# A change to a kernel

A Trainium2 kernel in Tile for eight cores. Each change is traced through the code before it is run; then its result is given, and at the end why.

## The inputs

From the reference program:

~~~python
kernel_name = 'mk_recurrent_d1_jaxref_r2_4894c2'
_drawn_inputs = setup_float32
def setup_float32(seed: int=0):
    np.random.seed(seed)
    _w = jnp.asarray
    def _L0_attn_setup():
        import jax, jax.numpy as jnp
        import numpy as np
        LN_EPS = 1e-05
        key = jax.random.key(0)
        ks = jax.random.split(key, 5)
        B, S, E, H = (4, 512, 512, 16)
        sd = E ** (-0.5)
        return {'x': jax.random.normal(ks[0], (B, S, E), jnp.float32), 'Wq': jax.random.normal(ks[1], (E, E), jnp.float32) * sd, 'Wk': jax.random.normal(ks[2], (E, E), jnp.float32) * sd, 'Wv': jax.random.normal(ks[3], (E, E), jnp.float32) * sd, 'bias_table': jax.random.normal(ks[4], (2 * S - 1, H), jnp.float32) * 0.02, 'ln_gamma': jnp.ones((E,), jnp.float32), 'ln_beta': jnp.zeros((E,), jnp.float32)}
    _L0_attn_in = _L0_attn_setup()
    def _L0_ffn_setup():
        import jax, jax.numpy as jnp
        import numpy as np
        import math
        BETA = 0.9
        THRESHOLD = 1.0
        NUM_STEPS = 5
        ALPHA = 2.0
        @jax.custom_vjp
        def spike_fn(u):
            return (u > 0).astype(u.dtype)
        def _spike_fwd(u):
            return (spike_fn(u), u)
        def _spike_bwd(u, g):
            s = jnp.pi / 2.0 * ALPHA * u
            return (g * (ALPHA / 2.0) / (1.0 + s * s),)
        spike_fn.defvjp(_spike_fwd, _spike_bwd)
        key = jax.random.key(0)
        k1, k2, k3 = jax.random.split(key, 3)
        n_embd = 512
        x = jax.random.normal(k1, (4, 1024, n_embd), dtype=jnp.float32)
        W_fc = jax.random.normal(k2, (4 * n_embd, n_embd), dtype=jnp.float32) / math.sqrt(n_embd)
        W_proj = jax.random.normal(k3, (n_embd, 4 * n_embd), dtype=jnp.float32) / math.sqrt(4 * n_embd)
        return {'x': x, 'W_fc': W_fc, 'W_proj': W_proj}
    _L0_ffn_in = _L0_ffn_setup()
    _d = {'L0_attn_x': _L0_attn_in['x'], 'L0_attn_Wq': _L0_attn_in['Wq'], 'L0_attn_Wk': _L0_attn_in['Wk'], 'L0_attn_Wv': _L0_attn_in['Wv'], 'L0_attn_bias_table': _L0_attn_in['bias_table'], 'L0_attn_ln_gamma': _L0_attn_in['ln_gamma'], 'L0_attn_ln_beta': _L0_attn_in['ln_beta'], 'L0_ffn_W_fc': _L0_ffn_in['W_fc'], 'L0_ffn_W_proj': _L0_ffn_in['W_proj']}
    _x0 = _d['L0_attn_x']
    _d['L0_attn_x'] = jax.random.normal(jax.random.fold_in(jax.random.key(0), 1), (8, 1024, 512), dtype=_x0.dtype)
    del _x0
    return _d
def setup_float32(seed=0):
    import zlib
    import numpy as np
    out = dict(_drawn_inputs(seed))
    spreads = {'L0_attn_ln_gamma': (1.0, 0.2), 'L0_attn_ln_beta': (0.0, 0.1)}
    factors = {'L0_attn_Wq': 6.036, 'L0_attn_Wk': 5.863}
    for name, (base, spread) in spreads.items():
        noise = np.random.default_rng([zlib.crc32(name.encode()), seed]).standard_normal(out[name].shape)
        drawn = base * np.exp(spread * noise) if base else spread * noise
        out[name] = jnp.asarray(drawn.astype(out[name].dtype))
    for name, factor in factors.items():
        out[name] = (out[name] * factor).astype(out[name].dtype)
    return out
def setup_inputs():
    return {k: jnp.asarray(v).astype(jnp.bfloat16) for k, v in setup_float32(0).items()}
~~~

## The kernel

This version passes the check below.

~~~python
import contextlib
from collections import deque
import numpy as np
import concourse.bass as bass
import concourse.tile as tile
from concourse import mybir
from concourse.masks import make_identity
BF = mybir.dt.bfloat16
F32 = mybir.dt.float32
I32 = mybir.dt.int32
U16 = mybir.dt.uint16
AF = mybir.ActivationFunctionType
ALU = mybir.AluOpType
PSUM = bass.MemoryType.PSUM
DRAM = bass.MemoryType.DRAM
S, E, H, D, F = 1024, 512, 16, 32, 2048
NB, EK, FT = 8, 4, 16
SCALE = E ** -0.5
LN_EPS = 1e-5
SHIFT = 4.0
SUM_LO, SUM_HI = 1e-30, 1e30
XW = 1152
TABW = 1280
ENGINES = [getattr(mybir.EngineType, e) for e in ("PE", "DVE", "Activation", "Pool", "SP")]
MESH = ("core_a", "core_b", "hbm")
def input_shard_spec():
    return {
        "L0_attn_x": (MESH, None, None),
        "L0_attn_Wq": (("core_a", "core_b"), "hbm"),
        "L0_attn_Wk": (("core_a", "core_b"), "hbm"),
        "L0_attn_Wv": (("core_a", "core_b"), "hbm"),
        "L0_ffn_W_fc": (MESH, None),
        "L0_ffn_W_proj": (None, MESH),
    }
def _spike_count(y):
    mem = np.float32(0.0)
    count = 0
    for _ in range(5):
        reset = np.float32(1.0) if mem - np.float32(1.0) > 0 else np.float32(0.0)
        mem = np.float32(np.float32(np.float32(0.9) * mem) + y) - reset
        count += int(mem - np.float32(1.0) > 0)
    return count
def _spike_thresholds():
    found = []
    for k in range(1, 6):
        lo, hi = np.float32(0.0), np.float32(2.0)
        while np.nextafter(lo, hi) < hi:
            mid = np.float32((lo + hi) / np.float32(2.0))
            if _spike_count(mid) >= k:
                hi = mid
            else:
                lo = mid
        found.append(float(lo))
    return found
def kernel(tc, ins, outs):
    nc = tc.nc
    out = outs[0]
    x_in = ins["L0_attn_x"]
    groups = [list(range(8))]
    thresholds = _spike_thresholds()
    levels = [(k / 5.0) / (1.0 + np.exp(-k / 5.0)) for k in range(1, 6)]
    with contextlib.ExitStack() as stack:
        pool = lambda name, bufs, **kw: stack.enter_context(tc.tile_pool(name=name, bufs=bufs, **kw))
        const = pool("const", 1)
        small = pool("small", 8)
        work = pool("work", 2)
        ppool = pool("p", 26)
        xtoep = pool("xtoep", 2)
        gat = pool("gat", 2)
        dram = pool("dram", 1, space=DRAM)
        sc_pool = pool("sc", 3, space=PSUM)
        misc_pool = pool("misc", 2, space=PSUM)
        def misc(shape, dt=F32):
            return misc_pool.tile(shape, dt, name="misc", tag="misc")
        x_sb = const.tile([128, NB, E], BF, name="x_sb")
        wsh = ppool.tile([128, 3, 256], BF, name="wsh", tag="p")
        for i, nm in enumerate("kqv"):
            nc.scalar.dma_start(out=wsh[:, i, :], in_=ins["L0_attn_W" + nm][:, :])
        for t in range(0, NB, 2):
            nc.sync.dma_start(out=x_sb[:, t:t + 2, :], in_=x_in[0, t * 128:(t + 2) * 128, :].rearrange("(a p) c -> p a c", p=128))
        tab = work.tile([128, 8, H], BF, name="tab", tag="tab", bufs=1)
        rows = 2 * 512 - 1
        nc.sync.dma_start(out=tab[:, 0:7, :], in_=ins["L0_attn_bias_table"][0:896, :].rearrange("(a p) h -> p a h", p=128))
        nc.sync.dma_start(out=tab[0:127, 7, :], in_=ins["L0_attn_bias_table"][896:rows, :])
        fsh = ppool.tile([128, 2, 512], BF, name="fsh", tag="p")
        nc.sync.dma_start(out=fsh[:], in_=ins["L0_ffn_W_fc"][:, :].rearrange("(i p) c -> p i c", p=128))
        psh = ppool.tile([128, 4, 256], BF, name="psh", tag="p")
        nc.sync.dma_start(out=psh[:], in_=ins["L0_ffn_W_proj"][:, :].rearrange("(a p) c -> p a c", p=128))
        gamma = const.tile([128, E], BF, name="gamma")
        beta = const.tile([128, E], BF, name="beta")
        for t, nm in ((gamma, "gamma"), (beta, "beta")):
            nc.sync.dma_start(out=t[:], in_=ins["L0_attn_ln_" + nm][:].unsqueeze(0).broadcast_to([128, E]))
        head = tc.manual_schedule(engines={mybir.EngineType.PE, mybir.EngineType.DVE, mybir.EngineType.Activation})
        head.__enter__()
        ident = const.tile([128, 128], BF, name="ident")
        make_identity(nc, ident[:])
        nexpo = const.tile([128, 1], F32, name="nexpo")
        nc.gpsimd.memset(nexpo[:], -0.5)
        flip = const.tile([128, 128], BF, name="flip")
        negone = const.tile([128, 128], BF, name="negone")
        nc.vector.memset(negone[:], -1.0 / D)
        blk = const.tile([128, 128], BF, name="blk")
        nc.vector.memset(blk[:], 0.0)
        for j in range(4):
            nc.vector.memset(blk[32 * j:32 * j + 32, 32 * j:32 * j + 32], 1.0)
        onecol = const.tile([128, 1], BF, name="onecol")
        nc.vector.memset(onecol[:], 1.0)
        def gather(dst, src):
            with tc.collective(replica_groups=groups, shared_outs=[dst[:]], sems=1) as cc:
                (recv,) = cc.sems
                inc = cc.remote_dma_broadcast_einops(dst[:], src, remote_sem=recv, repeat="R p f -> S p R f")
                cc.wait_inc(recv, inc, acquire=[dst[:]])
        wq_all = gat.tile([128, 8, 768], BF, name="wq_all", tag="big")
        wmine = ppool.tile([128, 3, 2, 128], BF, name="wmine", tag="p")
        ps = misc([128, 3, 2, 128], BF)
        for i in range(3):
            for j in range(2):
                nc.tensor.transpose(ps[:, i, j, :], wsh[:, i, j * 128:(j + 1) * 128], ident[:])
        nc.scalar.copy(wmine[:], ps[:])
        gather(wq_all, wmine[:].rearrange("p i j c -> p (i j c)"))
        wview = wq_all[:].rearrange("p (a b) (i j c) -> p a b i j c", b=2, i=3, j=2)
        def wqkv(nm, g, e):
            return wview[:, g, e // 2, "kqv".index(nm), e % 2, :]
        xnT = const.tile([128, EK, S], BF, name="xnT")
        o_bias = const.tile([128, NB, E], BF, name="o_bias")
        xnR = o_bias[:].rearrange("p (e a) c -> p e (a c)", e=EK)
        def moments(src):
            st = small.tile([128, 6], F32, name="st", tag="st")
            nc.vector.bn_stats(st[:], src)
            return st
        def rescale(st):
            mv = small.tile([128, 2], F32, name="mv", tag="mv")
            nc.vector.bn_aggr(mv[:], st[:])
            rstd = small.tile([128, 1], F32, name="rstd", tag="rstd")
            nc.vector.tensor_scalar(rstd[:], mv[:, 1:2], LN_EPS, None, op0=ALU.add)
            nc.gpsimd.tensor_tensor(rstd[:], rstd[:], nexpo[:], op=ALU.pow)
            return mv, rstd
        def norm_in(t, mv, rstd):
            xn = work.tile([128, E], BF, name="xn", tag="xn")
            nc.vector.tensor_scalar(xn[:], x_sb[:, t, :], mv[:, 0:1], rstd[:], op0=ALU.subtract, op1=ALU.mult)
            cols = slice(t * 128, t * 128 + 128)
            ps = sc_pool.tile([128, EK, 128], F32, name="xr", tag="sc")
            for e in range(EK):
                nc.tensor.matmul(ps[:, e, :], xn[:, e * 128:(e + 1) * 128], flip[:], start=e == 0, stop=e == EK - 1)
            nc.scalar.copy(xnR[:, :, cols], ps[:])
            ps = misc([128, EK, 128], BF)
            for e in range(EK):
                nc.tensor.transpose(ps[:, e, :], xn[:, e * 128:(e + 1) * 128], ident[:])
            nc.scalar.copy(xnT[:, :, cols], ps[:])
        st, sc_in = {}, {}
        for t in range(NB + 2):
            if t < NB:
                st[t] = moments(x_sb[:, t, :])
            if t == 0:
                nc.vector.tensor_copy(flip[:], ident[:, ::-1])
            if 0 <= t - 1 < NB:
                sc_in[t - 1] = rescale(st[t - 1])
            if t >= 2:
                norm_in(t - 2, *sc_in[t - 2])
        head.__exit__(None, None, None)
        order = tc.manual_schedule(engines={mybir.EngineType.PE})
        order.__enter__()
        kT = const.tile([128, 4, S], BF, name="kT")
        qT = const.tile([128, 4, S], BF, name="qT")
        kvar = const.tile([128, 4], F32, name="kvar")
        SH = {}
        def proj_k(g):
            ssb = small.tile([128, 2], BF, name="ssb", tag="ssb")
            ss = small.tile([128, 2], F32, name="ss", tag="ss")
            for c in range(2):
                yield 1.05
                ps = misc([128, 512])
                for e in range(EK):
                    nc.tensor.matmul(ps[:], wqkv("k", g, e), xnR[:, e, c * 512:(c + 1) * 512], start=e == 0, stop=e == EK - 1)
                kc = kT[:, g, c * 512:(c + 1) * 512]
                nc.vector.tensor_copy(kc, ps[:])
                junk = work.tile([128, 512], BF, name="qsq", tag="qsq")
                if g == 0:
                    nc.scalar.activation(junk[:], ps[:], AF.Square, accum_out=ss[:, c:c + 1])
                else:
                    nc.vector.scalar_tensor_tensor(junk[:], kc, 1.0, kc, op0=ALU.mult, op1=ALU.mult, accum_out=ss[:, c:c + 1])
                nc.vector.tensor_copy(ssb[:, c:c + 1], ss[:, c:c + 1])
            yield 0.1
            ps = misc([128, 1])
            for c in range(2):
                nc.tensor.matmul(ps[:], blk[:], ssb[:, c:c + 1], start=c == 0, stop=c == 1)
            nc.vector.tensor_scalar(kvar[:, g:g + 1], ps[:], SHIFT * SHIFT / (D * S), None, op0=ALU.mult)
        def proj_q(g, hf):
            yield 0.0
            yield 1.05
            cols = slice(hf * 512, hf * 512 + 512)
            ps = misc([128, 512])
            for e in range(EK):
                nc.tensor.matmul(ps[:], wqkv("q", g, e), xnT[:, e, cols], start=e == 0, stop=e == EK - 1)
            nc.vector.tensor_copy(qT[:, g, cols], ps[:])
            qsq = work.tile([128, 512], BF, name="qsq", tag="qsq")
            if g == 0 and hf == 0:
                nc.scalar.activation(qsq[:], ps[:], AF.Square)
            else:
                nc.vector.tensor_tensor(qsq[:], qT[:, g, cols], qT[:, g, cols], op=ALU.mult)
            yield 0.27
            ps2 = misc([128, 512])
            nc.tensor.matmul(ps2[:], blk[:], qsq[:], start=True, stop=True)
            sh = work.tile([128, 512], U16, name="shift", tag="shift", bufs=5)
            SH[(g, hf)] = sh[:].bitcast(BF)
            msq = work.tile([128, 512], BF, name="msq", tag="msq", bufs=1)
            nc.vector.tensor_scalar(msq[:], ps2[:], kvar[:, g:g + 1], None, op0=ALU.mult)
            half = work.tile([128, 512], U16, name="half", tag="half", bufs=1)
            nc.vector.tensor_scalar(half[:], msq[:].bitcast(U16), 1, None, op0=ALU.logical_shift_right)
            nc.vector.tensor_scalar(sh[:], half[:], float(0x1FBD), None, op0=ALU.add)
        V1 = const.tile([128, NB, H, 34], BF, name="V1")
        nc.gpsimd.memset(V1[:, :, :, 32:33], 1.0)
        def proj_v(tb):
            yield 1.05
            ps = misc([128, 512])
            for e in range(EK):
                nc.tensor.matmul(ps[:].rearrange("p (a c) -> p a c", a=4), xnR[:, e, tb * 128:(tb + 1) * 128],
                                 wview[:, :, e // 2, 2, e % 2, :], start=e == 0, stop=e == EK - 1)
            nc.vector.tensor_copy(V1[:, tb, :, 0:32], ps[:].rearrange("p (h d) -> p h d", d=32))
        VP = []
        def prefix_v():
            yield 0.0
            Vp = gat.tile([128, NB - 1, E], BF, name="Vp", tag="big")
            VP.append(Vp)
            acc = ppool.tile([128, E], F32, name="vacc", tag="p")
            for i in range(7):
                v = V1[:, i, :, 0:32]
                av = acc[:].rearrange("p (h d) -> p h d", d=32)
                if i == 0:
                    nc.gpsimd.tensor_copy(av, v)
                else:
                    nc.gpsimd.tensor_tensor(av, av, v, op=ALU.add)
                nc.gpsimd.tensor_copy(Vp[:, i, :], acc[:])
        tabd = dram.tile([H, TABW], BF, name="tabd")
        def table():
            yield 0.6
            ps = misc([128, 8, 128], BF)
            for a in range(8):
                n = 128 if a < 7 else 127
                nc.tensor.transpose(ps[0:H, a, 0:n], tab[0:n, a, :], ident[0:n, 0:n])
            tabT = work.tile([H, TABW], BF, name="tabT", tag="tabT", bufs=1)
            flat = ps[0:H].rearrange("p a c -> p (a c)")
            nc.vector.tensor_copy(tabT[:, 0:rows], flat[:, 0:rows])
            nc.vector.tensor_copy(tabT[:, rows:TABW], flat[:, rows - 1:rows].broadcast_to([H, TABW - rows]))
            nc.sync.dma_start(out=tabd[:], in_=tabT[:])
        wfcT = const.tile([128, 8, EK * 256], BF, name="wfcT")
        wpT = const.tile([128, 8, 2 * E], BF, name="wpT")
        def share_fc():
            yield 1.0
            mine = ppool.tile([128, EK, 2, 128], BF, name="fmine", tag="p")
            for i in range(2):
                ps = misc([128, EK, 128], BF)
                for e in range(EK):
                    nc.tensor.transpose(ps[:, e, :], fsh[:, i, e * 128:(e + 1) * 128], ident[:])
                nc.vector.tensor_copy(mine[:, :, i, :], ps[:])
            gather(wfcT, mine[:].rearrange("p e i c -> p (e i c)"))
        def share_proj():
            yield 1.0
            mine = ppool.tile([128, 2, 4, 128], BF, name="pmine", tag="p")
            for i in range(2):
                ps = misc([128, 4, 128], BF)
                for a in range(4):
                    nc.tensor.transpose(ps[:, a, :], psh[:, a, i * 128:(i + 1) * 128], ident[:])
                nc.vector.tensor_copy(mine[:, i, :, :], ps[:])
            gather(wpT, mine[:].rearrange("p i a c -> p (i a c)"))
        o_sb = const.tile([128, NB, E], BF, name="o_sb")
        started = set()
        CHUNKS = [(0, 4), (4, 2), (6, 2)]
        def heads_of(t, pr, sb0, nsb, npr=1):
            return t[:, sb0:sb0 + nsb, pr * 64:(pr + npr) * 64]
        def bias_pair(pr):
            ps = None
            for jj in range(2):
                h = pr * 2 + jj
                xt = xtoep.tile([128, XW], BF, name="xt", tag="xt")
                src = bass.AP(tabd.tensor, tabd.offset + h * TABW, [[1, 128], [1, XW]])
                nc.sync.dma_start(out=xt[:], in_=src)
                yield 0.9
                if jj == 0:
                    ps = misc([128, NB, 2, 32])
                for dd in range(0, -8, -1):
                    nb = NB + dd
                    nc.tensor.matmul(ps[:, 0:nb, jj, :], xt[:, (dd + 7) * 128:(dd + 8) * 128], V1[:, -dd:NB, h, 0:32],
                                     start=dd == 0, stop=False)
                nc.tensor.matmul(ps[:, 1:NB, jj, :], xt[:, 1024:1152], VP[0][:, :, h * 32:h * 32 + 32], start=False, stop=True)
            nc.vector.tensor_copy(o_bias[:, :, pr * 64:pr * 64 + 64], ps[:].rearrange("p s j d -> p s (j d)"))
            started.add(pr)
            for c, (sb0, nsb) in enumerate(CHUNKS):
                if (pr, c) in started:
                    ov = heads_of(o_sb, pr, sb0, nsb)
                    nc.gpsimd.tensor_tensor(ov, ov, heads_of(o_bias, pr, sb0, nsb), op=ALU.add)
        P = {}
        def burst(c, g, b):
            sb0, nsb = CHUNKS[c]
            hf, w, n = sb0 // 4, nsb * 128, 4 // nsb
            off = sb0 * 128 - hf * 512
            pp = [ppool.tile([128, 2, 512], BF, name="p", tag="p") for _ in range(2)]
            sc = [sc_pool.tile([128, 2, 512], F32, name="sc", tag="sc") for _ in range(2)]
            for i in range(n):
                tb = b * n + i
                P[(c, g, tb)] = [(p, i * w) for p in pp]
                for j in range(4):
                    r = slice(32 * j, 32 * j + 32)
                    nc.tensor.matmul(sc[j // 2][:, j % 2, i * w:(i + 1) * w], kT[r, g, tb * 128:(tb + 1) * 128],
                                     qT[r, g, sb0 * 128:sb0 * 128 + w], start=i == 0, stop=False, tile_position=(32 * j, 0))
            for i in range(n):
                for j in range(4):
                    r = slice(32 * j, 32 * j + 32)
                    nc.tensor.matmul(sc[j // 2][:, j % 2, i * w:(i + 1) * w], negone[r, :], SH[(g, hf)][r, off:off + w],
                                     start=False, stop=i == n - 1, tile_position=(32 * j, 0))
            for i in range(2):
                nc.scalar.activation(pp[i][:], sc[i][:], AF.Exp, scale=SCALE)
        rsum = const.tile([128, H, NB], F32, name="rsum")
        def pv(c, g, part, parts):
            sb0, nsb = CHUNKS[c]
            nh = 4 // parts
            h0 = g * 4 + part * nh
            ps = None
            for jj in range(nh):
                if jj * nsb % 4 == 0:
                    yield 0.85
                if ps is None:
                    ps = misc([128, nh, nsb, 33])
                j = part * nh + jj
                for sb in range(nsb):
                    for tb in range(NB):
                        p, o = P[(c, g, tb)][j // 2]
                        nc.tensor.matmul(ps[:, jj, sb, :], p[:, j % 2, o + sb * 128:o + (sb + 1) * 128], V1[:, tb, g * 4 + j, 0:33],
                                         start=tb == 0, stop=tb == NB - 1)
            rs = rsum[:, h0:h0 + nh, sb0:sb0 + nsb]
            nc.vector.tensor_copy(rs, ps[:, :, :, 32])
            rcp = small.tile([128, nh, nsb], F32, name="rcp", tag="rcp")
            nc.vector.reciprocal(rcp[:], rs)
            rb = rcp[:].unsqueeze(3).broadcast_to([128, nh, nsb, 32])
            prs = list(range(h0 // 2, (h0 + nh) // 2))
            ov = heads_of(o_sb, prs[0], sb0, nsb, len(prs)).rearrange("p s (j d) -> p j s d", j=nh)
            if all(pr in started for pr in prs):
                bv = heads_of(o_bias, prs[0], sb0, nsb, len(prs)).rearrange("p s (j d) -> p j s d", j=nh)
                tmp = work.tile([128, nh, nsb, 32], F32, name="tmp", tag="tmp")
                nc.vector.tensor_tensor(tmp[:], ps[:, :, :, 0:32], rb, op=ALU.mult)
                nc.gpsimd.tensor_tensor(ov, bv, tmp[:], op=ALU.add)
            else:
                assert not any(pr in started for pr in prs)
                nc.vector.tensor_tensor(ov, ps[:, :, :, 0:32], rb, op=ALU.mult)
            for pr in prs:
                started.add((pr, c))
        hT = {}
        def fc(hf, ft, late=False):
            yield 1.05
            if ft % 2 == 0:
                hT[(hf, ft // 2)] = ppool.tile([128, 2, 512], BF, name="hT", tag="p")
            ps = misc([128, 512])
            for e in range(EK):
                nc.tensor.matmul(ps[:], wfcT[:, ft // 2, e * 256 + (ft % 2) * 128:e * 256 + (ft % 2) * 128 + 128],
                                 xnT[:, e, hf * 512:hf * 512 + 512], start=e == 0, stop=e == EK - 1)
            u = work.tile([128, 512], BF, name="u", tag="u")
            dst = hT[(hf, ft // 2)][:, ft % 2, :]
            if late:
                nc.scalar.activation(u[:], ps[:], AF.Relu)
                eng = nc.vector if ft % 2 else nc.gpsimd
                eng.tensor_tensor(dst, u[:], u[:], op=ALU.mult)
            else:
                nc.vector.tensor_scalar(u[:], ps[:], 0.0, None, op0=ALU.max)
                nc.gpsimd.tensor_tensor(dst, u[:], u[:], op=ALU.mult)
        G = {}
        def proj(hf, tt):
            ps = None
            for ft in range(FT):
                if ft % 4 == 0:
                    yield 1.05
                if ps is None:
                    ps = misc([128, 512])
                nc.tensor.matmul(ps[:], hT[(hf, ft // 2)][:, ft % 2, tt * 128:(tt + 1) * 128],
                                 wpT[:, ft // 2, (ft % 2) * E:(ft % 2 + 1) * E], start=ft == 0, stop=ft == FT - 1)
            y = ppool.tile([128, 512], F32, name="y", tag="p")
            nc.scalar.copy(y[:], ps[:])
            gt = work.tile([128, E], BF, name="g", tag="g", bufs=4)
            G[hf * 4 + tt] = gt
            nc.vector.tensor_scalar(gt[:], y[:], thresholds[0], float(levels[0]), op0=ALU.is_gt, op1=ALU.mult)
            for k in range(1, 5):
                lv = work.tile([128, 512], BF, name="lv", tag="lv")
                nc.vector.tensor_scalar(lv[:], y[:], thresholds[k], float(levels[k]), op0=ALU.is_gt, op1=ALU.mult)
                nc.vector.tensor_tensor(gt[:], gt[:], lv[:], op=ALU.max)
            waiting.append(hf * 4 + tt)
            finish_waiting()
        def finish(sb):
            mv, rstd = rescale(moments(o_sb[:, sb, :]))
            z = work.tile([128, E], BF, name="z", tag="z")
            nc.vector.tensor_scalar(z[:], o_sb[:, sb, :], mv[:, 0:1], rstd[:], op0=ALU.subtract, op1=ALU.mult)
            nc.vector.tensor_tensor(z[:], z[:], gamma[:], op=ALU.mult)
            nc.vector.tensor_tensor(z[:], z[:], beta[:], op=ALU.add)
            fin = gat.tile([128, E], BF, name="fin", tag="fin")
            every = gat.tile([128, 8, E], BF, name="every", tag="big")
            nc.vector.tensor_tensor(z[:], z[:], G[sb][:], op=ALU.mult)
            nc.vector.tensor_tensor(fin[:], z[:], x_sb[:, sb, :], op=ALU.add)
            gather(every, fin[:])
            nc.sync.dma_start(out=out[:, sb * 128:(sb + 1) * 128, :].rearrange("r p e -> p r e"), in_=every[:])
        def check_sums(c):
            sb0, nsb = CHUNKS[c]
            ok = work.tile([128, H, nsb], F32, name="ok", tag="ok", bufs=1)
            rs = rsum[:, :, sb0:sb0 + nsb]
            nc.vector.tensor_scalar(ok[:], rs, SUM_LO, None, op0=ALU.is_ge)
            nc.vector.scalar_tensor_tensor(ok[:], rs, SUM_HI, ok[:], op0=ALU.is_le, op1=ALU.mult)
            low = small.tile([128, 1], BF, name="low", tag="low", bufs=1)
            nc.vector.tensor_reduce(low[:], ok[:], axis=mybir.AxisListType.XY, op=ALU.min)
            return low
        def read_check(low, c):
            ps = misc([1, 1])
            nc.tensor.matmul(ps[:], low[:], onecol[:], start=True, stop=True)
            flag = small.tile([1, 1], I32, name="flag", tag="flag", bufs=2)
            nc.vector.tensor_scalar(flag[:], ps[:], 127.5, None, op0=ALU.is_lt)
            bad = nc.values_load(flag[0:1, 0:1], min_val=0, max_val=1)
            tc.mark_branch_hint_location(f"sums{c}", bad, engines=ENGINES)
            return bad
        def fall_back(bad, c):
            with tc.If(bad > 0, preferred_fallthrough_block=True, label=f"sums{c}"):
                true_max_attention(c)
            checked.add(c)
            finish_waiting()
        def true_max_attention(c):
            with tc.For_i(CHUNKS[c][0], sum(CHUNKS[c]), 1) as sb:
                with tc.For_i(0, 4, 1) as g:
                    slow = gat.tile([128, 6144], BF, name="slow", tag="big")
                    qs, ks = slow[:, 0:128], slow[:, 128:1152]
                    p, pT = (slow[:, a:a + 1024].rearrange("p (a c) -> p a c", a=2) for a in (1152, 2176))
                    vs = slow[:, 3200:3200 + NB * 4 * 34].rearrange("p (t h d) -> p t h d", t=NB, h=4)
                    on = slow[:, 4288:4416]
                    sc = sc_pool.tile([128, 2, 512], F32, name="sc", tag="sc")
                    aux = sc_pool.tile([128, 1024], F32, name="aux", tag="sc")
                    ps_slow = aux[:, 0:256].bitcast(BF).rearrange("p (i c) -> p i c", i=4)
                    acc = aux[:, 512:545]
                    nc.vector.tensor_copy(qs, qT[:, bass.ds(g, 1), bass.ds(sb * 128, 128)].rearrange("p g c -> p (g c)"))
                    nc.vector.tensor_copy(ks, kT[:, bass.ds(g, 1), :].rearrange("p g c -> p (g c)"))
                    nc.vector.tensor_copy(vs, V1[:, :, bass.ds(g * 4, 4), :])
                    for j in range(4):
                        r = slice(32 * j, 32 * j + 32)
                        for i in range(2):
                            nc.tensor.matmul(sc[:, i, :], qs[r, :], ks[r, i * 512:(i + 1) * 512],
                                             start=True, stop=True, tile_position=(32 * j, 0))
                        mx = small.tile([128, 1], F32, name="mx", tag="mx", bufs=1)
                        nc.vector.tensor_reduce(mx[:], sc[:].rearrange("p a c -> p (a c)"), axis=mybir.AxisListType.X, op=ALU.max)
                        nc.vector.tensor_scalar(mx[:], mx[:], -SCALE, None, op0=ALU.mult)
                        nc.scalar.activation(p, sc[:], AF.Exp, scale=SCALE, bias=mx[:])
                        for i in range(2):
                            for k in range(4):
                                nc.tensor.transpose(ps_slow[:, k, :], p[:, i, k * 128:(k + 1) * 128], ident[:])
                            nc.vector.tensor_copy(pT[:, i, :], ps_slow.rearrange("p i c -> p (i c)"))
                        for tb in range(NB):
                            nc.tensor.matmul(acc, pT[:, tb // 4, (tb % 4) * 128:(tb % 4 + 1) * 128], vs[:, tb, j, 0:33],
                                             start=tb == 0, stop=tb == NB - 1)
                        rc = small.tile([128, 1], F32, name="rc", tag="rc", bufs=1)
                        nc.vector.reciprocal(rc[:], acc[:, 32:33])
                        nc.vector.tensor_scalar(on[:, 32 * j:32 * j + 32], acc[:, 0:32], rc[:], None, op0=ALU.mult)
                    sl = (slice(None), bass.ds(sb, 1), bass.ds(g * 128, 128))
                    nc.vector.tensor_tensor(o_sb[sl].rearrange("p s d -> p (s d)"), on, o_bias[sl].rearrange("p s d -> p (s d)"), op=ALU.add)
        def run(gen):
            for _ in gen:
                pass
        waiting = []
        checked = set()
        def chunk_of(sb):
            return next(c for c, (a, n) in enumerate(CHUNKS) if a <= sb < a + n)
        def finish_waiting():
            while waiting and chunk_of(waiting[0]) in checked:
                finish(waiting.pop(0))
        class Filler:
            def __init__(self):
                self.items = deque()
                self.cost = None
                self.gen = None
            def add(self, gen, front=False):
                (self.items.appendleft if front else self.items.append)(gen)
            def spend(self, credit):
                while True:
                    if self.gen is None:
                        if not self.items:
                            return 0.0
                        self.gen = self.items.popleft()
                        self.cost = next(self.gen, None)
                    if self.cost is not None and credit < self.cost * 0.6:
                        return credit
                    if self.cost is not None:
                        credit -= self.cost
                        self.cost = next(self.gen, None)
                    if self.cost is None:
                        self.gen = None
        def weave(*gens):
            live = list(gens)
            pending = [next(g, None) for g in live]
            while any(p is not None for p in pending):
                for i, g in enumerate(live):
                    if pending[i] is not None:
                        yield pending[i]
                        pending[i] = next(g, None)
        def seq(*gens):
            for g in gens:
                yield from g
        def step(gen, n=1):
            for _ in range(n):
                next(gen, None)
        k0, q0 = proj_k(0), proj_q(0, 0)
        step(k0)
        step(q0, 2)
        step(k0)
        step(q0)
        step(k0)
        run(proj_v(0))
        run(k0)
        run(proj_v(1))
        run(q0)
        fill = Filler()
        fill.add(share_fc())
        fill.add(share_proj())
        fill.add(weave(proj_k(1), proj_q(1, 0), *[proj_v(tb) for tb in range(2, 5)]))
        fill.add(weave(proj_k(2), proj_q(2, 0), *[proj_v(tb) for tb in range(5, 8)]))
        fill.add(prefix_v())
        fill.add(table())
        fill.add(weave(proj_k(3), proj_q(3, 0), fc(0, 0), fc(0, 1)))
        for g in range(4):
            fill.add(weave(proj_q(g, 1), seq(fc(0, 2 + 2 * g), fc(0, 3 + 2 * g))))
        for pr in range(8):
            fill.add(bias_pair(pr))
            if pr < 6:
                fill.add(fc(0, 10 + pr))
        for tt in range(4):
            fill.add(proj(0, tt))
        for ft in range(FT):
            fill.add(fc(1, ft))
        for tt in range(2):
            fill.add(proj(1, tt))
        credit = 0.0
        prev = None
        pending = None
        for c, (sb0, nsb) in enumerate(CHUNKS):
            for g in range(4):
                attn = iter(())
                for b in range(2 * nsb):
                    burst(c, g, b)
                    if b == 0 and prev is not None:
                        parts = CHUNKS[prev[0]][1] // 2
                        attn = seq(*[pv(*prev, i, parts) for i in range(parts)])
                    credit += 1.97
                    for _ in range(2 if b == 0 else 1):
                        cost = next(attn, None)
                        credit -= cost or 0.0
                    if pending is not None and g == 0:
                        if b == 1 and nsb == 2:
                            run(attn)
                            low = check_sums(pending)
                        if b == 2:
                            bad = read_check(low, pending)
                        if b == 3:
                            assert all(pr in started for pr in range(8))
                            fall_back(bad, pending)
                            pending = None
                    credit = fill.spend(credit)
                run(attn)
                prev = (c, g)
            pending = c
        parts = CHUNKS[prev[0]][1] // 2
        for i in range(parts):
            run(pv(*prev, i, parts))
        low = check_sums(pending)
        fill.spend(1e9)
        p2 = proj(1, 2)
        step(p2, 3)
        bad = read_check(low, pending)
        run(p2)
        fall_back(bad, pending)
        run(proj(1, 3))
        order.__exit__(None, None, None)
~~~

## The check

Each version is built for the chip and then run in the instruction-level simulator with its race detector on. The run must end, and the outputs must be finite and agree with the reference within bounds. A version can fail by a data race, a semaphore race, a deadlock, NaN or inf, wrong values, a read of memory that it has not written, or a refusal by the build. The simulator fills memory that was never written with NaN and refuses most reads of bytes that still belong to an earlier tile. Tile gives a tile its slot at its first write; tiles of one tag take their slots in the order in which the code first writes them, while other ready work may be reordered; a deadlock over slots is found when the kernel is built.

## Change 1, to the kernel above

~~~diff
--- before.py
+++ after.py
@@ -18,7 +18,7 @@
 SCALE = E ** -0.5
 LN_EPS = 1e-5
 SHIFT = 4.0
-SUM_LO, SUM_HI = 1e-30, 1e30
+SUM_LO, SUM_HI = 1e29, 1e30
 XW = 1152
 TABW = 1280
 ENGINES = [getattr(mybir.EngineType, e) for e in ("PE", "DVE", "Activation", "Pool", "SP")]
~~~

### Trace

1. The diff has one hunk: `SUM_LO` goes from `1e-30` to `1e29`, and `SUM_HI` stays at `1e30`. Its only reader is `check_sums`, `nc.vector.tensor_scalar(ok[:], rs, SUM_LO, None, op0=ALU.is_ge)`. No tile, tag, bank, shape or semaphore is edited.

2. Are the sums inside [1e29, 1e30]? Each entry of `rsum` is a sum of 1024 exponentials `exp(SCALE*(s - shift))`, with the shift derived from `msq` and `SHIFT` = 4. The passing bounds cover sixty decades, and a sum of 1e29 would need an exponent near 60. To escape the fallback, every one of 16 heads × `nsb` blocks on all 128 partitions would have to fall in the top decade. That does not happen, so `ok` has zeros and `low` is 0 on practically every partition.

3. `read_check` multiplies `low` by `onecol`, which sums over 128 partitions and gives about 0. `is_lt 127.5` gives 1, and the int32 `flag` is 1, within `min_val=0, max_val=1`. `tc.If(bad > 0, ...)` is therefore taken for c = 0, 1 and 2. The change makes `true_max_attention` run, while its instructions were already built before the change. The question is now whether that body is right when executed.

4. Loops: c = 0 has sb 0..3, c = 1 has 4..5, c = 2 has 6..7, each with g 0..3. Do the slices of `slow` overlap? `qs` 0:128, `ks` 128:1152, `p` 1152:2176, `pT` 2176:3200, `vs` 3200:4288 (8·4·34 = 1088), `on` 4288:4416. All are disjoint and under 6144.

5. PSUM: `sc` is 4096 bytes, two banks. `aux` is two banks: `ps_slow` takes fp32 columns 0:256 of its first bank, and `acc` takes 512:545 of its second. The transposes' bit clearing therefore cannot touch `acc`, since the Trainium skill's PSUM page states that a zero region is the one bank. Score matmuls for j and j+1 use different row tiles on the same banks, but the exp and the max read `sc` between them, so Tile orders the rewrite behind those reads. This closes.

6. Arithmetic: `sc` is queries by keys; `mx` = max × -SCALE; `p` is at most 1. Transposes give `pT` as keys by queries, and `vs[:, tb, j, 0:33]` supplies V with the ones column. `kT` and `V1` both come from `xnR`, so key order agrees. The result is divided by column 32 and `o_bias` is added. `assert all(pr in started ...)` covers the c = 0 and c = 1 calls, and `fill.spend(1e9)` drains the pairs before the last. Values of this route should agree with the reference.

7. Who writes each byte the loop's copies read? `qT`: `proj_q(g, 0)` and `proj_q(g, 1)` fill both halves before attention on them. `kT`: both halves are written by `proj_k`. Both close.

8. `nc.vector.tensor_copy(vs, V1[:, :, bass.ds(g * 4, 4), :])` reads the full last dimension, 0:34. `V1` is `const.tile([128, NB, H, 34], ...)`. Its writers are `nc.gpsimd.memset(V1[:, :, :, 32:33], 1.0)`, column 32 only, and `nc.vector.tensor_copy(V1[:, tb, :, 0:32], ...)`, columns 0..31. Does anything write column 33? No other line names `V1` as an output. The other readers stop short: `pv` uses `0:33`, while `bias_pair` and `prefix_v` use `0:32`.

9. Could column 33 hold bytes from an earlier tile? `const` has one buffer and separately named tiles held throughout, so these bytes are fresh. They hold the simulator's NaN fill. On the first trip (c = 0, sb 0, g 0) the copy reads 8·4 = 32 such elements per partition and writes them into `vs` column 33.

10. Does the NaN reach an output? The matmul takes `vs[:, tb, j, 0:33]`, so column 33 is never multiplied. The final values would stay finite. The fault is the read itself, in the first fallback trip, before any score is computed.

11. Remaining: `slow` shares tag `big` with `every`, first written in code order, and the slot cycle was already judged at build with the same instructions. Every core takes the same branch, so the gathers that follow still pair.

12. Weighing: forcing the fallback is certain. The first certain fault is the read of `V1[..., 33]`, which no line writes; the other accesses of the loop close. A checker that names the NaN rather than the read would put it under E. A pass would need the copy of an unused element to be tolerated. The forecast is a read of never-written memory.

Verdict before the run: it reads memory that it has not written, or goes out of bounds (chance of passing: 23 in 100).

### Result

The version read memory that it had not written, or went out of bounds.

~~~text
concourse.bass_interp.WorkerFailure: Worker process crashed during simulation: 1 (exit code 1), 2 (exit code 1), 3 (exit code 1), 4 (exit code 1), 5 (exit code 1), 6 (exit code 1), 7 (exit code 1), 8 (exit code 1)
Worker 1 raised RuntimeError: Attempt to read data for sbuf tensor V1_352 (id: 58) accessed memory that's partially uninitialized
(The other workers' errors are in this exception's `raised`, and on stderr.)
~~~

## Trying a fix

Step 8 of the trace found it: the message's partially uninitialized `V1_352` is `V1`, whose column 33 no line writes, while the fallback's copy into `vs` reads all 34. The `V1` memset has to cover 32:34, initialising every later whole-row read.

~~~diff
--- before.py
+++ after.py
@@ -210,5 +210,5 @@
             nc.vector.tensor_scalar(sh[:], half[:], float(0x1FBD), None, op0=ALU.add)
         V1 = const.tile([128, NB, H, 34], BF, name="V1")
-        nc.gpsimd.memset(V1[:, :, :, 32:33], 1.0)
+        nc.gpsimd.memset(V1[:, :, :, 32:34], 1.0)
         def proj_v(tb):
             yield 1.05
~~~

The memset now fills both columns past the 32 value columns, so the copy into `vs` finds all 34 written. Matmuls still stop at 0:33, so no sum changes, and no space is added. The bound 1e29 stays and the fallback still runs. The remaining risk is a second fault in `true_max_attention`, which the first read hid, such as ordering around the shared `big` slots; its accesses otherwise close. Chance of passing: 83 in 100.

The patched version passed the check.

The run confirms that with column 33 written the kernel passes in the simulator, with `SUM_LO` still at 1e29; it was not run on a chip. The patch cures the read and adds no wait. It gives up one more column of memset, whose value reaches no output. The code shows another place to mend: the copy into `vs` could stop at column 33, exclusive, on both sides.

## Why change 1 failed

The deciding rule, no read of memory that was never written, comes from the check's own text: it applies to a copied element even where no later line uses it. The same copy stands in the passing kernel. What protected it there was that the arm `tc.If(bad > 0, ...)` was not taken with `SUM_LO = 1e-30`, which the pass implies.

On a chip the copied column 33 is dead: the matmul takes `vs[:, tb, j, 0:33]`, so by the code only the checker objects.

The trace in hindsight. The forecast was right. Step 8 decided it, and step 10 rightly placed the failure at the read. Two asides are wrong without touching the verdict. Step 6 says that `fill.spend(1e9)` drains the pairs before the last call, but the assert at the c = 0 call already requires all eight pairs. Step 10's "before any score is computed" holds only in the order of the code, since the score matmuls read `qs` and `ks` and need not wait for the copy into `vs`. Step 2's size of the sums is an estimate that no printed number fixes; the copy that reads all of `V1`'s columns stands inside the arm, so the failure shows that the branch was taken. The patched version's pass settles the doubts of steps 5, 6 and 11 for the simulator: PSUM sharing, the fallback's values, and the gathers after the branch.

To carry over. When a changed threshold makes a rarely taken arm run, check each read in that arm column by column against its writers, padding columns included.
